# A change to a kernel

A Trainium2 kernel in raw Bass. Each change is traced through the code before it is run; then its result is given, and at the end why.

## The inputs

From the reference program:

~~~python
kernel_name = 'mk_seq_postln_d1_jaxref_r4_98ecc4'
~~~

The reference program's inputs, by name, type and shape:

~~~text
L0_attn_hidden: float32 [8, 512, 512]
L0_attn_time_decay: float32 [512]
L0_attn_time_first: float32 [512]
L0_attn_time_mix_key: float32 [1, 1, 512]
L0_attn_time_mix_value: float32 [1, 1, 512]
L0_attn_time_mix_receptance: float32 [1, 1, 512]
L0_attn_Wk: float32 [512, 512]
L0_attn_Wv: float32 [512, 512]
L0_attn_Wr: float32 [512, 512]
L0_attn_Wo: float32 [512, 512]
L0_ffn_router_w: float32 [8, 512]
L0_ffn_down_w: float32 [8, 16, 512]
L0_ffn_up_w: float32 [8, 512, 16]
~~~

## The kernel

This version passes the check below. Parts that the changes do not touch are left out, as marked.

~~~python
import math
from contextlib import ExitStack
import concourse.bass as bass
from concourse import mybir
F32 = mybir.dt.float32
F32R = mybir.dt.float32r
ALU = mybir.AluOpType
ACT = mybir.ActivationFunctionType
AX = mybir.AxisListType
NB, T, H = 8, 512, 512
C = H // 128
NT = T // 128
E, I = 8, 16
EI = E * I
HD = EI + E
U = NB * C
LAST = NB - 1
NEG = -1e38
EPS = 1e-5
NKT = 4
NRW = 8
CLIP = 22.0
E_CLIP = math.exp(-CLIP)
TABLES = "natural_log_exp_and_others"
def rwkv_moe_postln(nc, x, xt, vec, wk, wv, wr, wo, dr, up, tri, out):
    with ExitStack() as ctx:
        def sb(name, shape, dt=F32):
            return ctx.enter_context(nc.sbuf_tensor(name, shape, dt))
        def bank(name):
            return ctx.enter_context(nc.psum_tensor(name, [128, 512], F32))
        def sem(name):
            return ctx.enter_context(nc.semaphore(name))
        WKH, WKL = sb("WKH", [128, C, H], F32R), sb("WKL", [128, C, H], F32R)
        WVH, WVL = sb("WVH", [128, C, H], F32R), sb("WVL", [128, C, H], F32R)
        WRH, WRL = sb("WRH", [128, C, H], F32R), sb("WRL", [128, C, H], F32R)
        WO = sb("WO", [128, C, H])
        DR = sb("DR", [128, C, HD])
        UP = sb("UP", [128, H])
        IDN = sb("IDN", [128, 128])
        TRI = sb("TRI", [128, E * E])
        VEC = sb("VEC", [128, 5, C])
        CST = sb("CST", [128, 4, C])
        XT = sb("XT", [128, C, T + 1])
        XN = [sb(f"XN{i}", [128, NT, H]) for i in range(2)]
        D = sb("D", [128, C, T])
        KT = [sb(f"KT{i}", [128, T]) for i in range(NKT)]
        KH, KL = sb("KH", [128, C, T], F32R), sb("KL", [128, C, T], F32R)
        VH, VL = sb("VH", [128, C, T], F32R), sb("VL", [128, C, T], F32R)
        RH, RL = sb("RH", [128, C, T], F32R), sb("RL", [128, C, T], F32R)
        M = sb("M", [128, T + 1])
        EX = [sb(f"EX{i}", [128, 2, T]) for i in range(2)]
        NUM, DEN = sb("NUM", [128, T + 1]), sb("DEN", [128, T + 1])
        NU, DQ = sb("NU", [128, T]), sb("DQ", [128, T])
        SCR = sb("SCR", [128, C, T])
        RW = [sb(f"RW{i}", [128, T]) for i in range(NRW)]
        X1T = sb("X1T", [128, C, T])
        HS = [sb(f"HS{i}", [128, NT, HD]) for i in range(2)]
        AGT = sb("AGT", [128, T])
        GS = sb("GS", [128, 3, NT * E])
        GM = sb("GM", [128, 3, NT])
        SUM1, SQ1, LV1, RS1, NM1 = (sb(n + "1", [128, 3 * NT]) for n in ("SUM", "SQ", "LV", "RS", "NM"))
        ST, MV = sb("ST", [128, 5, 6]), sb("MV", [128, 5, 2])
        SUM2, SQ2, LV2, RS2, NM2 = (sb(n + "2", [128, 3 * NT]) for n in ("SUM", "SQ", "LV", "RS", "NM"))
        PK = [bank("PK0"), bank("PK1")]
        PV, PR = bank("PV"), bank("PR")
        PP, PH, PT, PU = bank("PP"), bank("PH"), bank("PT"), bank("PU")
        TD, NTD, CC, QB = (CST[:, i, :] for i in range(4))
        JUNK = SCR[:, 3, :]
        def full(b, which, c):
            if b == 0:
                early = [AGT[:, :], UP[:, :]] + [h[:, :, :].rearrange("p n h -> p (n h)")[:, 0:T] for h in HS]
                return (SCR[:, c, :], RW[C + c][:, :], early[c])[which]
            if which == 2:
                return D[:, c, :]
            return KT[(C * (2 * (b - 1) + which) + c) % NKT][:, :]
        def xn_at(t):
            b, n = divmod(t, NT)
            return XT[:, n, 1:T + 1] if b == LAST else XN[b % 2][:, n, :]
        def col(t):
            b, n = divmod(t, NT)
            i = NT * (2 if b == LAST else b % 2) + n
            return slice(i, i + 1)
        STEPS = [(b, 0, NT) for b in range(LAST)] + [(LAST, 0, NT // 2), (LAST, NT // 2, NT)]
        spare = EX[1][:, :, :].rearrange("p a t -> p (a t)")
        def step_of(t):
            b, n = divmod(t, NT)
            return b + (b == LAST and n >= NT // 2)
        class Part:
            def __init__(self, k):
# ... lines 90 to 98 left out
                self.hs = hs[:, lo:hi, :]
                self.gs = [gs[:, i, E * lo:E * hi] for i in range(3)]
                self.gm = [gm[:, i, lo:hi] for i in range(3)]
                self.agt = (DQ if tail else AGT)[:, 128 * lo:128 * hi]
                self.turned_at = ((PK[0], PH)[lo // 2] if tail else PU)[:, 0:128 * (hi - lo)]
            def tiled(self, a):
                return a.rearrange("p (n h) -> p n h", n=self.n)
        PARTS = [Part(k) for k in range(len(STEPS))]
        def tail_bank(t, *banks):
            return banks[t % NT][:, :]
        def projected_at(t):
            return tail_bank(t, PP, PT, PK[0], PH) if t // NT == LAST else PP[:, :]
        def turned_at(t):
            return tail_bank(t, PK[1], PV, PK[1], PV) if t // NT == LAST else PT[:, :]
        def x1t_at(t):
            b, n = divmod(t, NT)
            if b == LAST:
                return D[:, :, 128 * n:128 * n + 128]
            return X1T[:, 2 + t % 2, :].rearrange("p (c t) -> p c t", c=C)
        def hidden_at(t):
            return ((PR, PP)[t % 2] if t // NT == LAST else PH)[:, 0:HD]
        def up_at(t):
            return tail_bank(t, PT, PU, PK[1], PV) if t // NT == LAST else PU[:, :]
        MEASURED = [NT * (LAST - 2) + 3, NT * (LAST - 1) + 1, NT * (LAST - 1) + 3, NT * LAST + 1, NT * LAST + 3]
        def squared(t):
            return t + 1 - sum(m <= t for m in MEASURED)
        def hs_at(t):
            p = PARTS[step_of(t)]
            return p.hs[:, t - p.tiles[0], :]
        def sems(names):
            return {n: sem("s_" + n) for n in names.split()}
        q = sems("vec ws00 ws01 ws02 ws10 ws11 ws12 ws20 ws21 ws22 wo dr up tri out0 out1 out2 out3 xt0 xt1 xt2 xt3 xn0 xn1 xn2 xn3 xm0 xm1 xm2 xm3 "
                 "cm idn etd td cc hw lwk lw z0 d0 "
                 "d kt hi lo k v r kc vc rc m w rl eb ea eq den p num bb c e rr t g ln f rw "
                 "wo_ res sq1 lv1 rs1 nm1 nrp tr x1t h hc gx gm gd gr gs gw gt ge gq ga gk gg "
                 "sa se sl sg sh agd agt agc up_ res2 st2 mv2 sq2 lv2 rs2 nm2 nrm2")
        block = ctx.enter_context(nc.Block())
        SLOTS = range(U)
        def tiles_of(s):
            if s < C:
                return []
            if s < C * LAST:
                return [s - C]
            return list(range(NT * (LAST - 1), NT * LAST))[2 * (s - C * LAST):2 * (s - C * LAST) + 2]
        def batch(b):
            return 0 <= b < NB
        def gated(s):
            if s == U - 1:
                return LAST - 1
            return s // C - 2 if s % C == 1 and batch(s // C - 2) else None
        @block.sync
        def _(eng):
            def load_xt(b, c):
                if b:
                    eng.wait_ge(q["kt"], 3 * C * (b - 1) + 2 * C + c + 1)
                eng.dma_start(XT[:, c, 1:T + 1], xt[b, 128 * c:128 * c + 128, :]).then_inc(q[f"xt{c}"], 16)
            def load_xn(b, n):
                if b == LAST:
                    eng.wait_ge(q["kt"], 3 * C * NB)
                    eng.dma_start(XT[:, n, 1:T + 1], x[b, 128 * n:128 * n + 128, :]).then_inc(q[f"xt{n}"], 16)
                    return
                if b >= 2:
                    eng.wait_ge(q[f"out{n}"], 16 * (b - 1))
                eng.dma_start(XN[b % 2][:, n, :], x[b, 128 * n:128 * n + 128, :])\
                   .then_inc(q[f"x{'nm'[b % 2]}{n}"], 16)
            def store(b, n):
                eng.wait_ge(q["nrm2"], NT * b + n + 1)
                eng.dma_start(out[b, 128 * n:128 * n + 128, :], xn_at(NT * b + n)).then_inc(q[f"out{n}"], 16)
            def load_w(dst, src, s, lo=0, hi=H):
                eng.dma_start(dst[:, :, lo:hi], src.rearrange("(c p) n -> p c n", p=128)[:, :, lo:hi])\
                   .then_inc(q[s], 16)
            eng.dma_start(VEC[:, :, :], vec).then_inc(q["vec"], 16)
            for c in range(C):
                load_xt(0, c)
            for i, (lo, hi) in enumerate(((0, 128), (128, 256), (256, H))):
                load_w(X1T, wk, f"ws0{i}", lo, hi)
                load_w(XN[0], wv, f"ws1{i}", lo, hi)
                load_w(XN[1], wr, f"ws2{i}", lo, hi)
            for c in range(C):
                load_xt(1, c)
            load_w(WO, wo, "wo")
            load_w(DR, dr, "dr", 0, HD)
            eng.dma_start(TRI[:, :], tri).then_inc(q["tri"], 16)
            for i in range(2):
                eng.wait_ge(q["lw"], i + 1)
                eng.wait_ge(q["vr"[i]], C)
                for n in range(NT):
                    load_xn(i, n)
            eng.dma_start(UP[:, :], up).then_inc(q["up"], 16)
            for c in range(C):
                load_xt(2, c)
            for b in range(1, LAST):
                for n in range(2 if b >= 2 else 0):
                    store(b - 2, n)
                for n in range(2 if b >= 2 else 0):
                    load_xn(b, n)
                for c in range(C):
                    if b + 2 <= LAST:
                        load_xt(b + 2, c)
                    elif b == LAST - 1:
                        load_xn(LAST, c)
                for n in range(2, NT if b >= 2 else 0):
                    store(b - 2, n)
                for n in range(2, NT if b >= 2 else 0):
                    load_xn(b, n)
            for b in range(LAST - 2, NB):
                for n in range(NT):
                    store(b, n)
            for n in range(NT):
                eng.wait_ge(q[f"out{n}"], 16 * NB)
        @block.tensor
        def _(eng):
            def whole(dst, stage, u, which):
                o = slice(128 * u, 128 * u + 128)
                eng.wait_ge(q[f"ws{which}{min(u, 2)}"], 16)
                for c in range(C):
                    if u == 0:
                        eng.wait_ge(q["kt"], C * which + c + 1)
                    last = eng.matmul(dst[:, :], stage[:, c, o], full(0, which, c), start=(c == 0), stop=(c == C - 1))
                return last
# ... lines 219 to 237 left out
            def key(u):
                if u >= 2:
                    eng.wait_ge(q["num"], u - 1)
                last = split(PK[u % 2], (WKH, WKL), KH, KL, u, 0, "kc") if u >= C else whole(PK[u % 2], X1T, u, 0)
                last.then_inc(q["k"], 1)
            def value(u):
                eng.wait_ge(q["c"], u)
                last = split(PV, (WVH, WVL), VH, VL, u, 1, "vc") if u >= C else whole(PV, XN[0], u, 1)
                last.then_inc(q["v"], 1)
            def rec(u):
                eng.wait_ge(q["rw"], u)
                last = split(PR, (WRH, WRL), RH, RL, u, 2, "rc") if u >= C else whole(PR, XN[1], u, 2)
                last.then_inc(q["r"], 1)
            def projected(t, chunks):
                b, n = divmod(t, NT)
                for c in chunks:
                    last = eng.matmul(projected_at(t), RW[(C * b + c) % NRW][:, 128 * n:128 * n + 128], WO[:, c, :],
                                      start=(c == 0), stop=(c == C - 1))
                return last
            def project(t):
                b, n = divmod(t, NT)
                if n == 0:
                    eng.wait_ge(q["rw"], C * (b + 1))
                if t == 0:
                    eng.wait_ge(q["wo"], 16)
                else:
                    eng.wait_ge(q["res"], t)
                projected(t, range(C)).then_inc(q["wo_"], 1)
            def project_most(t):
                n = t % NT
                eng.wait_ge(q["rw"], U - 1)
                if n == 0:
                    eng.wait_ge(q["res"], NT * LAST)
                elif n == 1:
                    eng.wait_ge(q["x1t"], NT * LAST)
                elif n == 2:
                    eng.wait_ge(q["num"], U - 1)
                else:
                    eng.wait_ge(q["hc"], NT * LAST)
                projected(t, range(C - 1))
            def project_rest(t):
                eng.wait_ge(q["rw"], U)
                projected(t, range(C - 1, C)).then_inc(q["wo_"], 1)
            def turn(t):
                b, n = divmod(t, NT)
                if t == 0:
                    eng.wait_ge(q["idn"], 1)
                elif b < LAST:
                    eng.wait_ge(q["x1t"], t)
                elif n == 0:
                    eng.wait_ge(q["num"], U)
                elif n == 1:
                    eng.wait_ge(q["c"], U)
                else:
                    eng.wait_ge(q["x1t"], t - 1)
                eng.wait_ge(q["nrp"], t + 1)
                for c in range(C):
                    last = eng.transpose(turned_at(t)[:, 128 * c:128 * c + 128],
                                         xn_at(t)[:, 128 * c:128 * c + 128], IDN[:, :])
                last.then_inc(q["tr"], 1)
            def hidden(t):
                b, n = divmod(t, NT)
                if t == 0:
                    eng.wait_ge(q["dr"], 16)
                if b == LAST and n == 0:
                    eng.wait_ge(q["rw"], U)
                elif b == LAST and n == 1:
                    eng.wait_ge(q["res"], NT * LAST + 1)
                elif b == LAST:
                    eng.wait_ge(q["hc"], t - 1)
                elif t:
                    eng.wait_ge(q["hc"], t)
                eng.wait_ge(q["x1t"], t + 1)
                for c in range(C):
                    last = eng.matmul(hidden_at(t), x1t_at(t)[:, c, :], DR[:, c, :],
                                      start=(c == 0), stop=(c == C - 1))
                last.then_inc(q["h"], 1)
            def ffn_turn(k):
                p = PARTS[k]
                eng.wait_ge(q["agd"], k + 1)
                if p.b == LAST:
                    eng.wait_ge(q["res"], NT * LAST + 3 + k - LAST)
                else:
                    eng.wait_ge(q["res2"], NT * k)
                for n in range(p.n):
                    o = slice(128 * n, 128 * n + 128)
                    last = eng.transpose(p.turned_at[:, o], p.s2[:, o], IDN[:, :])
                last.then_inc(q["agt"], 1)
            def ffn_up(t):
                b, n = divmod(t, NT)
                k = step_of(t)
                o = 128 * (t - PARTS[k].tiles[0])
                if t == 0:
                    eng.wait_ge(q["up"], 16)
                eng.wait_ge(q["agc"], k + 1)
                if b == LAST and n == 0:
                    eng.wait_ge(q["res"], t + 2)
                elif b == LAST and n >= 2:
                    eng.wait_ge(q["x1t"], t + 1)
                else:
                    eng.wait_ge(q["res2"], t)
                eng.matmul(up_at(t), PARTS[k].agt[:, o:o + 128], UP[:, :],
                           start=True, stop=True).then_inc(q["up_"], 1)
            eng.wait_ge(q["z0"], 1)
            for _ in range(5):
                eng.matmul(PP[:, :], RW[0][:, 0:128], RW[0][:, :], start=True, stop=True)
            key(0)
            key(1)
            value(0)
            for s in SLOTS:
                b, j = divmod(s, C)
                t2, t3 = NT * (b - 2), NT * (b - 3)
# ... lines 350 to 352 left out
                if j == 3 and s < U - 1 and batch(b - 2):
                    ffn_up(t2 + 1)
                if j == 0 and batch(b - 3):
                    ffn_up(t3 + 3)
                if j == 0:
                    for t in now[:1]:
# ... lines 359 to 380 left out
                if j == 2 and s < U - 2 and batch(b - 2):
                    ffn_up(t2)
            t5, t6, t7 = (NT * (LAST - i) for i in (2, 1, 0))
            project_most(t7)
            hidden(t6 + 3)
            project_most(t7 + 1)
            ffn_up(t5)
            project_most(t7 + 2)
            project_most(t7 + 3)
            for n in range(NT):
                project_rest(t7 + n)
            ffn_up(t5 + 1)
            turn(t7)
            ffn_up(t5 + 2)
            turn(t7 + 1)
            hidden(t7)
            turn(t7 + 2)
            hidden(t7 + 1)
            turn(t7 + 3)
            ffn_up(t5 + 3)
            hidden(t7 + 2)
            hidden(t7 + 3)
            ffn_turn(LAST - 1)
            for n in range(NT):
                ffn_up(t6 + n)
            ffn_turn(LAST)
            ffn_up(t7)
            ffn_up(t7 + 1)
            ffn_turn(LAST + 1)
            ffn_up(t7 + 2)
            ffn_up(t7 + 3)
        @block.scalar
        def _(eng):
            eng.preload_act_table_set(TABLES)
            def act(s, *a, **k):
                eng.activation(*a, **k).then_inc(q[s], 1)
            def decay_gates(u):
                j, w, ex = u % C, PK[u % 2], EX[u % 2]
                eng.wait_ge(q["w"], u + 1)
                if u >= 2:
                    eng.wait_ge(q["num"], u - 1)
                    eng.wait_ge(q["bb"], u - 1)
                    eng.wait_ge(q["e"], u - 1)
                if u == 0:
                    eng.wait_ge(q["cc"], 2)
                act("rl", ex[:, 0, :], w[:, :], ACT.Relu, scale=-1.0)
                act("rl", ex[:, 1, :], w[:, :], ACT.Relu, bias=QB[:, j:j + 1], scale=-1.0)
                act("rl", w[:, :], w[:, :], ACT.Relu)
            def decay_exps(u):
                w, ex = PK[u % 2], EX[u % 2]
                eng.wait_ge(q["rl"], 3 * u + 1)
                act("eb", ex[:, 0, :], ex[:, 0, :], ACT.Exp, scale=-1.0)
                eng.wait_ge(q["rl"], 3 * u + 3)
                act("ea", w[:, :], w[:, :], ACT.Exp, scale=-1.0)
                act("eq", ex[:, 1, :], ex[:, 1, :], ACT.Exp, bias=CLIP, scale=-1.0)
            def receptance(u):
                eng.wait_ge(q["r"], u + 1)
                act("rr", PR[:, :], PR[:, :], ACT.Relu, bias=CLIP)
                eng.wait_ge(q["rr"], u + 1)
                act("t", PR[:, :], PR[:, :], ACT.Exp, scale=-1.0)
            def log_g(u):
                eng.wait_ge(q["g"], u + 1)
                act("ln", PR[:, :], PR[:, :], ACT.Ln, scale=math.exp(CLIP))
            def factor(u):
                eng.wait_ge(q["ln"], u + 1)
                act("f", PR[:, :], PR[:, :], ACT.Exp, scale=-1.0)
            def highs(b, which, chunks=range(C)):
                high, done, freed = ((KH, "k", "kc"), (VH, "v", "vc"), (RH, "r", "rc"))[which]
                for c in chunks:
                    eng.wait_ge(q["kt"], C * (3 * b + which) + c + 1)
                    if b > 1 and c < C - 1:
                        eng.wait_ge(q[freed], (C - 1) * (b - 2) + c + 1)
                    elif b > 1:
                        eng.wait_ge(q[done], C * b)
                    act("hi", high[:, c, :], full(b, which, c), ACT.Copy)
            def spread(t):
                eng.wait_ge(q["res"], t + 1)
                act("sq1", JUNK, xn_at(t), ACT.Square, bias=SUM1[:, col(t)], scale=-float(H),
                    accum_out=SQ1[:, col(t)])
                eng.wait_ge(q["sq1"], t + 1)
                act("lv1", LV1[:, col(t)], SQ1[:, col(t)], ACT.Ln, bias=EPS, scale=float(H) ** -3)
                eng.wait_ge(q["lv1"], t + 1)
                act("rs1", RS1[:, col(t)], LV1[:, col(t)], ACT.Exp, scale=-0.5)
            def spread2(t):
                if t in MEASURED:
                    i = MEASURED.index(t)
                    eng.wait_ge(q["mv2"], i + 1)
                    act("lv2", LV2[:, col(t)], MV[:, i, 1:2], ACT.Ln, bias=EPS)
                else:
                    eng.wait_ge(q["res2"], t + 1)
                    act("sq2", JUNK, xn_at(t), ACT.Square, bias=SUM2[:, col(t)], scale=-float(H),
                        accum_out=SQ2[:, col(t)])
                    eng.wait_ge(q["sq2"], squared(t))
                    act("lv2", LV2[:, col(t)], SQ2[:, col(t)], ACT.Ln, bias=EPS, scale=float(H) ** -3)
                eng.wait_ge(q["lv2"], t + 1)
                act("rs2", RS2[:, col(t)], LV2[:, col(t)], ACT.Exp, scale=-0.5)
            def turned(t):
                eng.wait_ge(q["tr"], t + 1)
                if t == NT * LAST:
                    eng.wait_ge(q["lo"], 3 * C * LAST)
                elif 2 <= t < NT * LAST:
                    eng.wait_ge(q["h"], t - 1)
                act("x1t", x1t_at(t), turned_at(t).rearrange("p (c t) -> p c t", c=C), ACT.Copy)
            def hidden_copy(t):
                eng.wait_ge(q["h"], t + 1)
                act("hc", hs_at(t), hidden_at(t), ACT.Copy)
            def ffn_in(k):
                p = PARTS[k]
                eng.wait_ge(q["hc"], p.tiles[-1] + 1)
                eng.wait_ge(q["agd"], min(k, LAST))
                act("sa", p.tiled(p.s1), p.hs[:, :, 0:EI], ACT.Relu, bias=CLIP)
                eng.wait_ge(q["gd"], k + 1)
                act("gx", p.gs[0], p.gs[0], ACT.Exp)
                eng.wait_ge(q["sa"], k + 1)
                act("se", p.s1, p.s1, ACT.Exp, scale=-1.0)
                eng.wait_ge(q["se"], k + 1)
                act("sl", p.s1, p.s1, ACT.Ln, bias=1.0, scale=math.exp(CLIP))
                eng.wait_ge(q["sl"], k + 1)
                act("sg", p.s1, p.s1, ACT.Exp, scale=-1.0)
            def ffn_out(k):
                p = PARTS[k]
                eng.wait_ge(q["agt"], k + 1)
                eng.wait_ge(q["up_"], NT * min(k, LAST - 1))
                act("agc", p.agt, p.turned_at, ACT.Copy)
            eng.wait_ge(q["vec"], 16)
            act("etd", NTD, VEC[:, 0, :], ACT.Exp)
            def high_weights(i):
                stage, high = ((X1T, WKH), (XN[0], WVH), (XN[1], WRH))[i]
                for n in range(3):
                    eng.wait_ge(q[f"ws{i}{n}"], 16)
                act("hw", high[:, :, :], stage[:, :, :], ACT.Copy)
# ... lines 512 to 514 left out
            for s in SLOTS:
# ... lines 516 to 546 left out
                for t in past[1:]:
                    turned(t)
                if s < U - 1:
                    decay_exps(s + 1)
# ... lines 551 to 554 left out
                if j == 0 and batch(b - 3):
                    spread2(t3 + 3)
                if j == 3 and s < U - 1 and batch(b - 2):
                    spread2(t2 + 1)
                for t in now[:1]:
                    spread(t)
                if s == 3:
                    highs(1, 2)
                for t in past[1:] if s < U - 2 else []:
                    hidden_copy(t)
            t5, t6, t7 = (NT * (LAST - i) for i in (2, 1, 0))
            ffn_in(LAST - 1)
            spread2(t5)
            spread(t7)
            spread(t7 + 1)
            spread2(t5 + 1)
            spread(t7 + 2)
            turned(t7)
            spread(t7 + 3)
            turned(t7 + 1)
            hidden_copy(t7)
            turned(t7 + 2)
            hidden_copy(t7 + 1)
            turned(t7 + 3)
            ffn_in(LAST)
            hidden_copy(t7 + 2)
            hidden_copy(t7 + 3)
            ffn_out(LAST - 1)
            spread2(t5 + 2)
            ffn_in(LAST + 1)
            spread2(t5 + 3)
            spread2(t6)
            ffn_out(LAST)
            spread2(t6 + 1)
            spread2(t6 + 2)
            ffn_out(LAST + 1)
            spread2(t6 + 3)
            for n in range(NT):
                spread2(t7 + n)
        @block.vector
        def _(eng):
            def scan_max(u):
                j = u % C
                eng.wait_ge(q["k"], u + 1)
                eng.wait_ge(q["w"], u)
                eng.tensor_tensor_scan(M[:, 1:T + 1], TD[:, j:j + 1].to_broadcast([128, T]), PK[u % 2][:, :], NEG,
                                       ALU.add, ALU.max).then_inc(q["m"], 1)
            def lead(u):
                j, pk = u % C, PK[u % 2]
                eng.wait_ge(q["m"], u + 1)
                eng.scalar_tensor_tensor(out=pk[:, :], in0=pk[:, :], scalar=NTD[:, j:j + 1],
                                         in1=M[:, 0:T], op0=ALU.add, op1=ALU.subtract).then_inc(q["w"], 1)
            def scan_den(u):
                eng.wait_ge(q["eb"], u + 1)
                eng.wait_ge(q["ea"], u + 1)
                eng.wait_ge(q["e"], u)
                eng.tensor_tensor_scan(DEN[:, 1:T + 1], PK[u % 2][:, :], EX[u % 2][:, 0, :], 0.0, ALU.mult, ALU.add)\
                   .then_inc(q["den"], 1)
            def value_kept(u):
                b = EX[u % 2][:, 0, :]
                eng.wait_ge(q["v"], u + 1)
                eng.wait_ge(q["den"], u + 1)
                eng.tensor_tensor(b, b, PV[:, :], ALU.mult).then_inc(q["p"], 1)
            def value_now(u):
                eng.wait_ge(q["eq"], u + 1)
                eng.wait_ge(q["p"], u + 1)
                eng.tensor_tensor(PV[:, :], EX[u % 2][:, 1, :], PV[:, :], ALU.mult).then_inc(q["bb"], 1)
            def scan_num(u):
                eng.wait_ge(q["p"], u + 1)
                eng.wait_ge(q["c"], u)
                eng.tensor_tensor_scan(NUM[:, 1:T + 1], PK[u % 2][:, :], EX[u % 2][:, 0, :], 0.0, ALU.mult, ALU.add)\
                   .then_inc(q["num"], 1)
            def numerator(u):
                eng.wait_ge(q["num"], u + 1)
                eng.wait_ge(q["bb"], u + 1)
                eng.wait_ge(q["rw"], u)
                eng.tensor_tensor(NU[:, :], NUM[:, 0:T], PV[:, :], ALU.add).then_inc(q["c"], 1)
            def gate(u):
                eng.wait_ge(q["e"], u + 1)
                eng.wait_ge(q["t"], u + 1)
                eng.scalar_tensor_tensor(out=PR[:, :], in0=PR[:, :], scalar=E_CLIP, in1=DQ[:, :],
                                         op0=ALU.add, op1=ALU.mult).then_inc(q["g"], 1)
            def weigh(u):
                eng.wait_ge(q["f"], u + 1)
                eng.wait_ge(q["c"], u + 1)
                if u >= NRW:
                    eng.wait_ge(q["wo_"], NT * ((u - NRW) // C + 1))
                eng.tensor_tensor(RW[u % NRW][:, :], NU[:, :], PR[:, :], ALU.mult).then_inc(q["rw"], 1)
            def mix(b, which, c):
                if b:
                    eng.wait_ge(q["d"], C // 2 + C * (b - 1) + c + 1)
                else:
                    eng.wait_ge(q["d0" if c % 2 else "d"], c // 2 + 1)
                if b and which < 2:
                    i = C * (2 * (b - 1) + which) + c
                    if i >= NKT:
                        eng.wait_ge(q["lo"], C * (3 * ((i - NKT) // (2 * C))) + (i - NKT) % (2 * C) + 1)
                eng.scalar_tensor_tensor(out=full(b, which, c), in0=D[:, c, :], scalar=VEC[:, 2 + which, c:c + 1],
                                         in1=XT[:, c, 0:T], op0=ALU.mult, op1=ALU.add).then_inc(q["kt"], 1)
            def mixes(b, which, *chunks):
                if batch(b):
                    for c in chunks:
                        mix(b, which, c)
            def residual(t):
                b, n = divmod(t, NT)
                if b == LAST:
                    eng.wait_ge(q[f"xt{n}"], 16 * (NB + 1))
                else:
                    eng.wait_ge(q[f"x{'nm'[b % 2]}{n}"], 16 * (b // 2 + 1))
                eng.wait_ge(q["wo_"], t + 1)
                eng.scalar_tensor_tensor(out=xn_at(t), in0=projected_at(t), scalar=1.0, in1=xn_at(t), op0=ALU.mult,
                                         op1=ALU.add, accum_out=SUM1[:, col(t)]).then_inc(q["res"], 1)
            def residual2(t):
                eng.wait_ge(q["up_"], t + 1)
                eng.scalar_tensor_tensor(out=xn_at(t), in0=up_at(t), scalar=1.0, in1=xn_at(t), op0=ALU.mult,
                                         op1=ALU.add, accum_out=SUM2[:, col(t)]).then_inc(q["res2"], 1)
            def moments2(t):
                i = MEASURED.index(t)
                eng.wait_ge(q["res2"], t + 1)
                eng.bn_stats(ST[:, i, :], xn_at(t)).then_inc(q["st2"], 1)
                eng.wait_ge(q["st2"], i + 1)
                eng.bn_aggr(MV[:, i, :], ST[:, i, :]).then_inc(q["mv2"], 1)
            def over(a, n):
                return a.unsqueeze(2).to_broadcast([128, n, E])
            def gate_scores(k):
                p = PARTS[k]
                eng.wait_ge(q["hc"], p.tiles[-1] + 1)
                eng.tensor_reduce(p.gm[0], p.hs[:, :, EI:HD], AX.X, ALU.max).then_inc(q["gm"], 1)
                eng.wait_ge(q["gm"], k + 1)
                eng.tensor_tensor(p.tiled(p.gs[0]), p.hs[:, :, EI:HD], over(p.gm[0], p.n), ALU.subtract)\
                   .then_inc(q["gd"], 1)
            def gate_top(k):
                p = PARTS[k]
                def pick(i):
                    return p.hs[:, :, EI:HD].unsqueeze(i).to_broadcast([128, p.n, E, E])
                gt, eq = (g.rearrange("p (n e f) -> p n e f", n=p.n, e=E) for g in (p.gt, p.eq))
                tri = TRI[:, :].rearrange("p (e f) -> p e f", e=E).unsqueeze(1).to_broadcast([128, p.n, E, E])
                if k == 0:
                    eng.wait_ge(q["tri"], 16)
                eng.wait_ge(q["agt"], min(k, LAST))
                eng.tensor_tensor(eq, pick(2), pick(3), ALU.is_equal).then_inc(q["ge"], 1)
                eng.tensor_tensor(gt, pick(2), pick(3), ALU.is_gt).then_inc(q["gt"], 1)
                eng.wait_ge(q["ge"], k + 1)
                eng.tensor_tensor(eq, eq, tri, ALU.mult).then_inc(q["gq"], 1)
                eng.wait_ge(q["gx"], k + 1)
                eng.tensor_reduce(p.gm[1], p.tiled(p.gs[0]), AX.X, ALU.add).then_inc(q["gs"], 1)
                eng.wait_ge(q["gq"], k + 1)
                eng.wait_ge(q["gt"], k + 1)
                eng.tensor_tensor(p.gt, p.gt, p.eq, ALU.add).then_inc(q["ga"], 1)
                eng.wait_ge(q["gs"], k + 1)
                eng.reciprocal(p.gm[2], p.gm[1]).then_inc(q["gr"], 1)
                eng.wait_ge(q["ga"], k + 1)
                eng.tensor_reduce(p.tiled(p.gs[2]), gt, AX.X, ALU.add).then_inc(q["gk"], 1)
                eng.wait_ge(q["gr"], k + 1)
                eng.tensor_tensor(p.tiled(p.gs[1]), p.tiled(p.gs[0]), over(p.gm[2], p.n), ALU.mult)\
                   .then_inc(q["gw"], 1)
                eng.wait_ge(q["gw"], k + 1)
                eng.wait_ge(q["gk"], k + 1)
                eng.scalar_tensor_tensor(out=p.gs[2], in0=p.gs[2], scalar=2.0, in1=p.gs[1],
                                         op0=ALU.is_lt, op1=ALU.mult).then_inc(q["gg"], 1)
            def silu(k):
                p = PARTS[k]
                eng.wait_ge(q["sg"], k + 1)
                eng.tensor_tensor(p.tiled(p.s1), p.tiled(p.s1), p.hs[:, :, 0:EI], ALU.mult).then_inc(q["sh"], 1)
                eng.wait_ge(q["sh"], k + 1)
                eng.wait_ge(q["gg"], k + 1)
                a, o = (s.rearrange("p (n i) -> p n i", i=I) for s in (p.s1, p.s2))
                eng.tensor_tensor(o, a, p.gs[2].unsqueeze(2).to_broadcast([128, p.n * E, I]), ALU.mult)\
                   .then_inc(q["agd"], 1)
# ... lines 724 to 728 left out
            eng.wait_ge(q["etd"], 1)
            eng.tensor_scalar(TD, NTD, -1.0, None, ALU.mult).then_inc(q["td"], 1)
            eng.wait_ge(q["td"], 1)
            eng.tensor_tensor(CC, TD, VEC[:, 1, :], ALU.add).then_inc(q["cc"], 1)
            eng.wait_ge(q["cc"], 1)
            eng.tensor_scalar(QB, CC, -1.0, CLIP, ALU.mult, ALU.add).then_inc(q["cc"], 1)
            def difference(c):
                eng.wait_ge(q[f"xt{c}"], 16)
                if c == 1:
                    eng.wait_ge(q["cm"], 1)
                eng.tensor_tensor(D[:, c, :], XT[:, c, 1:T + 1], XT[:, c, 0:T], ALU.subtract).then_inc(q["d0"], 1)
            def low_weights():
                eng.wait_ge(q["hw"], 1)
                eng.tensor_tensor(WKL[:, :, :], X1T[:, :, :], WKH[:, :, :].bitcast(F32), ALU.subtract)\
                   .then_inc(q["lwk"], 1)
# ... lines 744 to 752 left out
            for s in SLOTS:
# ... lines 754 to 796 left out
                if j == 2:
                    mixes(b + 1, 1, *((3,) if b else (2, 3)))
                    if s < U - 2 and batch(b - 2):
                        residual2(t2)
                if j == 3:
                    mixes(b + 1, 2, 3)
                    if s < U - 1 and batch(b - 2):
                        residual2(t2 + 2)
                if k is not None and s < U - 1:
                    silu(k)
                if s < U - 2 and gated(s + 1) is not None:
                    gate_scores(gated(s + 1))
            t5, t6, t7 = (NT * (LAST - i) for i in (2, 1, 0))
            residual2(t5)
            gate_top(LAST - 1)
            silu(LAST - 1)
            residual(t7)
            residual(t7 + 1)
            residual(t7 + 2)
            residual(t7 + 3)
            residual2(t5 + 1)
            residual2(t5 + 2)
            residual2(t5 + 3)
            gate_scores(LAST)
            moments2(t5 + 3)
            gate_top(LAST)
            gate_scores(LAST + 1)
            residual2(t6)
            silu(LAST)
            residual2(t6 + 1)
            gate_top(LAST + 1)
            moments2(t6 + 1)
            residual2(t6 + 2)
            silu(LAST + 1)
            residual2(t6 + 3)
            moments2(t6 + 3)
            residual2(t7)
            residual2(t7 + 1)
            moments2(t7 + 1)
            residual2(t7 + 2)
            residual2(t7 + 3)
            moments2(t7 + 3)
        @block.gpsimd
        def _(eng):
            def difference(b, c):
                if b == 0 and c == 0:
                    eng.wait_ge(q["cm"], 1)
                eng.wait_ge(q[f"xt{c}"], 16 * (b + 1))
                if b >= 2:
                    eng.wait_ge(q["lo"], 3 * C * (b - 2) + 2 * C + c + 1)
                eng.tensor_tensor(D[:, c, :], XT[:, c, 1:T + 1], XT[:, c, 0:T], ALU.subtract).then_inc(q["d"], 1)
            def lows(b, which, chunks=range(C)):
                hi, lo = ((KH, KL), (VH, VL), (RH, RL))[which]
                for c in chunks:
                    eng.wait_ge(q["hi"], C * (3 * (b - 1) + which) + c + 1)
                    eng.tensor_tensor(lo[:, c, :], full(b, which, c), hi[:, c, :].bitcast(F32), ALU.subtract)\
                       .then_inc(q["lo"], 1)
            def denominator(u):
                eng.wait_ge(q["den"], u + 1)
                eng.wait_ge(q["eq"], u + 1)
                eng.wait_ge(q["g"], u)
                eng.tensor_tensor(DQ[:, :], DEN[:, 0:T], EX[u % 2][:, 1, :], ALU.add).then_inc(q["e"], 1)
            def normalise(t):
                eng.wait_ge(q["rs1"], t + 1)
                eng.tensor_scalar(NM1[:, col(t)], SUM1[:, col(t)], RS1[:, col(t)], -1.0 / H, ALU.mult, ALU.mult)\
                   .then_inc(q["nm1"], 1)
                eng.wait_ge(q["nm1"], t + 1)
                eng.tensor_scalar(xn_at(t), xn_at(t), RS1[:, col(t)], NM1[:, col(t)], ALU.mult, ALU.add)\
                   .then_inc(q["nrp"], 1)
            def normalise2(t):
                i = MEASURED.index(t) if t in MEASURED else None
                total, scale = (SUM2[:, col(t)], -1.0 / H) if i is None else (MV[:, i, 0:1], -1.0)
                eng.wait_ge(q["rs2"], t + 1)
                eng.tensor_scalar(NM2[:, col(t)], total, RS2[:, col(t)], scale, ALU.mult, ALU.mult)\
                   .then_inc(q["nm2"], 1)
                eng.wait_ge(q["nm2"], t + 1)
                eng.tensor_scalar(xn_at(t), xn_at(t), RS2[:, col(t)], NM2[:, col(t)], ALU.mult, ALU.add)\
                   .then_inc(q["nrm2"], 1)
            eng.memset(XT[:, :, 0:1], 0.0).then_inc(q["cm"], 1)
# ... lines 876 to 881 left out
            def low_weights(i):
                stage, high, low = ((X1T, WKH, WKL), (XN[0], WVH, WVL), (XN[1], WRH, WRL))[i]
                eng.wait_ge(q["hw"], i + 1)
                eng.tensor_tensor(low[:, :, :], stage[:, :, :], high[:, :, :].bitcast(F32), ALU.subtract)\
                   .then_inc(q["lw"], 1)
            for s in SLOTS:
# ... lines 888 to 898 left out
                if j == 0 and batch(b - 3):
                    normalise2(t3 + 2)
                    normalise2(t3 + 3)
                if j == 2 and batch(b + 1):
                    lows(b + 1, 0)
                if s == 2:
                    low_weights(2)
                if j == 3 and batch(b + 1):
                    lows(b + 1, 1)
                if j == 3 and batch(b - 2):
                    if s < U - 1:
                        normalise2(t2)
                        normalise2(t2 + 1)
                if j == 3 and batch(b + 1):
                    lows(b + 1, 2)
                for t in now[:1]:
                    normalise(t)
            t5, t6, t7 = (NT * (LAST - i) for i in (2, 1, 0))
            normalise2(t5)
            normalise(t7)
            normalise(t7 + 1)
            normalise2(t5 + 1)
            normalise(t7 + 2)
            normalise(t7 + 3)
            normalise2(t5 + 2)
            normalise2(t5 + 3)
            for n in range(NT):
                normalise2(t6 + n)
            for n in range(NT):
                normalise2(t7 + n)
def kernel(L0_attn_hidden, L0_attn_time_decay, L0_attn_time_first, L0_attn_time_mix_key,
           L0_attn_time_mix_value, L0_attn_time_mix_receptance, L0_attn_Wk, L0_attn_Wv, L0_attn_Wr,
           L0_attn_Wo, L0_ffn_router_w, L0_ffn_down_w, L0_ffn_up_w):
    import numpy as np
    import concourse.bacc as bacc
    from concourse.bass_utils import run_bass_kernel_spmd
    x = np.ascontiguousarray(L0_attn_hidden)
    rows = [np.asarray(a).reshape(C, 128) for a in
            (L0_attn_time_decay, L0_attn_time_first, L0_attn_time_mix_key, L0_attn_time_mix_value,
             L0_attn_time_mix_receptance)]
    down = np.asarray(L0_ffn_down_w).reshape(EI, H)
    arrays = {
        "x": x,
        "xt": np.ascontiguousarray(x.transpose(0, 2, 1)),
        "vec": np.ascontiguousarray(np.stack(rows).transpose(2, 0, 1)),
        "wk": np.ascontiguousarray(L0_attn_Wk),
        "wv": np.ascontiguousarray(L0_attn_Wv),
        "wr": np.ascontiguousarray(L0_attn_Wr),
        "wo": np.ascontiguousarray(L0_attn_Wo),
        "dr": np.ascontiguousarray(np.concatenate([down, np.asarray(L0_ffn_router_w)]).T),
        "up": np.ascontiguousarray(np.asarray(L0_ffn_up_w).transpose(0, 2, 1).reshape(EI, H)),
        "tri": np.broadcast_to(np.tril(np.ones((E, E), np.float32), -1).reshape(1, E * E), (128, E * E)).copy(),
    }
    nc = bacc.Bacc("TRN2", target_bir_lowering=False, num_devices=1)
    args = [nc.dram_tensor("in_" + n, a.shape, mybir.dt.from_np(a.dtype), kind="ExternalInput").ap()
            for n, a in arrays.items()]
    out = nc.dram_tensor("out_0", (NB, T, H), F32, kind="ExternalOutput").ap()
    rwkv_moe_postln(nc, *args, out)
    r = run_bass_kernel_spmd(nc, [{"in_" + n: a for n, a in arrays.items()}], core_ids=[0])
    return r.results[0]["out_0"]
~~~

## The check

Each version is built for the chip and then run in the instruction-level simulator with its race detector on. The run must end, and the outputs must be finite and agree with the reference within bounds. A version can fail by a data race, a semaphore race, a deadlock, NaN or inf, wrong values, a read of memory that it has not written, or a refusal by the build. The simulator fills memory that was never written with NaN and refuses most reads of bytes that still belong to an earlier tile. The race detector takes semaphore waits and drains, with what follows from them, as order. Queue order serves between TensorE's matmuls and transposes, except in the row-tile case below; on another engine it does not order a compute instruction's write after an earlier compute instruction's read, whatever the distance. It also counts as data races, when nothing orders them, two engines on one PSUM bank and 32-partition quadrant, reads included; two matmuls from different row tiles of one tiling mode into one bank and quadrant; and two Pool instructions in which different Q7 cores both read or both write the same 16 partitions, the cores being counted from each operand's start partition. A wait on an engine's compute instruction covers its earlier compute instructions. Most reads of SBUF or PSUM bytes last written under another tensor's name are refused, padding included.

## Change 1, to the kernel above

~~~diff
--- before.py
+++ after.py
@@ -59,7 +59,7 @@
         GS = sb("GS", [128, 3, NT * E])
         GM = sb("GM", [128, 3, NT])
         SUM1, SQ1, LV1, RS1, NM1 = (sb(n + "1", [128, 3 * NT]) for n in ("SUM", "SQ", "LV", "RS", "NM"))
-        ST, MV = sb("ST", [128, 5, 6]), sb("MV", [128, 5, 2])
+        ST, MV = sb("ST", [128, 7, 6]), sb("MV", [128, 7, 2])
         SUM2, SQ2, LV2, RS2, NM2 = (sb(n + "2", [128, 3 * NT]) for n in ("SUM", "SQ", "LV", "RS", "NM"))
         PK = [bank("PK0"), bank("PK1")]
         PV, PR = bank("PV"), bank("PR")
@@ -118,10 +118,13 @@
         def hidden_at(t):
             return ((PR, PP)[t % 2] if t // NT == LAST else PH)[:, 0:HD]
         def up_at(t):
-            return tail_bank(t, PT, PU, PK[1], PV) if t // NT == LAST else PU[:, :]
+            if t // NT == LAST:
+                return tail_bank(t, PT, PU, PK[1], PV)
+            return tail_bank(t, PU, PR, PP, PU) if t // NT == LAST - 1 else PU[:, :]
         MEASURED = [NT * (LAST - 2) + 3, NT * (LAST - 1) + 1, NT * (LAST - 1) + 3, NT * LAST + 1, NT * LAST + 3]
-        def squared(t):
-            return t + 1 - sum(m <= t for m in MEASURED)
+        MEASURED1 = [NT * LAST + 1, NT * LAST + 3]
+        def squared(t, measured):
+            return t + 1 - sum(m <= t for m in measured)
         def hs_at(t):
             p = PARTS[step_of(t)]
             return p.hs[:, t - p.tiles[0], :]
@@ -130,7 +133,7 @@
         q = sems("vec ws00 ws01 ws02 ws10 ws11 ws12 ws20 ws21 ws22 wo dr up tri out0 out1 out2 out3 xt0 xt1 xt2 xt3 xn0 xn1 xn2 xn3 xm0 xm1 xm2 xm3 "
                  "cm idn etd td cc hw lwk lw z0 d0 "
                  "d kt hi lo k v r kc vc rc m w rl eb ea eq den p num bb c e rr t g ln f rw "
-                 "wo_ res sq1 lv1 rs1 nm1 nrp tr x1t h hc gx gm gd gr gs gw gt ge gq ga gk gg "
+                 "wo_ res st1 mv1 sq1 lv1 rs1 nm1 nrp tr x1t h hc gx gm gd gr gs gw gt ge gq ga gk gg "
                  "sa se sl sg sh agd agt agc up_ res2 st2 mv2 sq2 lv2 rs2 nm2 nrm2")
         block = ctx.enter_context(nc.Block())
         SLOTS = range(U)
@@ -334,6 +337,10 @@
                     eng.wait_ge(q["res"], t + 2)
                 elif b == LAST and n >= 2:
                     eng.wait_ge(q["x1t"], t + 1)
+                elif b == LAST - 1 and 0 < n < NT - 1:
+                    eng.wait_ge(q["hc"], NT * LAST + 2 + n)
+                elif b == LAST - 1 and n:
+                    eng.wait_ge(q["res2"], t - 2)
                 else:
                     eng.wait_ge(q["res2"], t)
                 eng.matmul(up_at(t), PARTS[k].agt[:, o:o + 128], UP[:, :],
@@ -390,23 +397,25 @@
             for n in range(NT):
                 project_rest(t7 + n)
             ffn_up(t5 + 1)
-            turn(t7)
-            ffn_up(t5 + 2)
-            turn(t7 + 1)
+            for n in range(2):
+                turn(t7 + n)
             hidden(t7)
             turn(t7 + 2)
             hidden(t7 + 1)
             turn(t7 + 3)
-            ffn_up(t5 + 3)
+            ffn_up(t5 + 2)
             hidden(t7 + 2)
             hidden(t7 + 3)
+            ffn_up(t5 + 3)
             ffn_turn(LAST - 1)
-            for n in range(NT):
-                ffn_up(t6 + n)
+            ffn_up(t6)
             ffn_turn(LAST)
+            ffn_up(t6 + 1)
             ffn_up(t7)
+            ffn_up(t6 + 2)
+            ffn_turn(LAST + 1)
+            ffn_up(t6 + 3)
             ffn_up(t7 + 1)
-            ffn_turn(LAST + 1)
             ffn_up(t7 + 2)
             ffn_up(t7 + 3)
         @block.scalar
@@ -454,11 +463,16 @@
                         eng.wait_ge(q[done], C * b)
                     act("hi", high[:, c, :], full(b, which, c), ACT.Copy)
             def spread(t):
-                eng.wait_ge(q["res"], t + 1)
-                act("sq1", JUNK, xn_at(t), ACT.Square, bias=SUM1[:, col(t)], scale=-float(H),
-                    accum_out=SQ1[:, col(t)])
-                eng.wait_ge(q["sq1"], t + 1)
-                act("lv1", LV1[:, col(t)], SQ1[:, col(t)], ACT.Ln, bias=EPS, scale=float(H) ** -3)
+                if t in MEASURED1:
+                    i = MEASURED1.index(t)
+                    eng.wait_ge(q["mv1"], i + 1)
+                    act("lv1", LV1[:, col(t)], MV[:, 5 + i, 1:2], ACT.Ln, bias=EPS)
+                else:
+                    eng.wait_ge(q["res"], t + 1)
+                    act("sq1", JUNK, xn_at(t), ACT.Square, bias=SUM1[:, col(t)], scale=-float(H),
+                        accum_out=SQ1[:, col(t)])
+                    eng.wait_ge(q["sq1"], squared(t, MEASURED1))
+                    act("lv1", LV1[:, col(t)], SQ1[:, col(t)], ACT.Ln, bias=EPS, scale=float(H) ** -3)
                 eng.wait_ge(q["lv1"], t + 1)
                 act("rs1", RS1[:, col(t)], LV1[:, col(t)], ACT.Exp, scale=-0.5)
             def spread2(t):
@@ -470,7 +484,7 @@
                     eng.wait_ge(q["res2"], t + 1)
                     act("sq2", JUNK, xn_at(t), ACT.Square, bias=SUM2[:, col(t)], scale=-float(H),
                         accum_out=SQ2[:, col(t)])
-                    eng.wait_ge(q["sq2"], squared(t))
+                    eng.wait_ge(q["sq2"], squared(t, MEASURED))
                     act("lv2", LV2[:, col(t)], SQ2[:, col(t)], ACT.Ln, bias=EPS, scale=float(H) ** -3)
                 eng.wait_ge(q["lv2"], t + 1)
                 act("rs2", RS2[:, col(t)], LV2[:, col(t)], ACT.Exp, scale=-0.5)
@@ -565,13 +579,10 @@
             t5, t6, t7 = (NT * (LAST - i) for i in (2, 1, 0))
             ffn_in(LAST - 1)
             spread2(t5)
-            spread(t7)
-            spread(t7 + 1)
-            spread2(t5 + 1)
-            spread(t7 + 2)
-            turned(t7)
-            spread(t7 + 3)
-            turned(t7 + 1)
+            for n in range(NT):
+                spread(t7 + n)
+            for n in range(2):
+                turned(t7 + n)
             hidden_copy(t7)
             turned(t7 + 2)
             hidden_copy(t7 + 1)
@@ -579,15 +590,16 @@
             ffn_in(LAST)
             hidden_copy(t7 + 2)
             hidden_copy(t7 + 3)
+            spread2(t5 + 1)
+            ffn_in(LAST + 1)
             ffn_out(LAST - 1)
             spread2(t5 + 2)
-            ffn_in(LAST + 1)
+            ffn_out(LAST)
             spread2(t5 + 3)
             spread2(t6)
-            ffn_out(LAST)
             spread2(t6 + 1)
+            ffn_out(LAST + 1)
             spread2(t6 + 2)
-            ffn_out(LAST + 1)
             spread2(t6 + 3)
             for n in range(NT):
                 spread2(t7 + n)
@@ -668,6 +680,12 @@
                 eng.wait_ge(q["up_"], t + 1)
                 eng.scalar_tensor_tensor(out=xn_at(t), in0=up_at(t), scalar=1.0, in1=xn_at(t), op0=ALU.mult,
                                          op1=ALU.add, accum_out=SUM2[:, col(t)]).then_inc(q["res2"], 1)
+            def moments(t):
+                i = MEASURED1.index(t)
+                eng.wait_ge(q["res"], t + 1)
+                eng.bn_stats(ST[:, 5 + i, :], xn_at(t)).then_inc(q["st1"], 1)
+                eng.wait_ge(q["st1"], i + 1)
+                eng.bn_aggr(MV[:, 5 + i, :], ST[:, 5 + i, :]).then_inc(q["mv1"], 1)
             def moments2(t):
                 i = MEASURED.index(t)
                 eng.wait_ge(q["res2"], t + 1)
@@ -691,7 +709,8 @@
                 tri = TRI[:, :].rearrange("p (e f) -> p e f", e=E).unsqueeze(1).to_broadcast([128, p.n, E, E])
                 if k == 0:
                     eng.wait_ge(q["tri"], 16)
-                eng.wait_ge(q["agt"], min(k, LAST))
+                if k < LAST:
+                    eng.wait_ge(q["agt"], k)
                 eng.tensor_tensor(eq, pick(2), pick(3), ALU.is_equal).then_inc(q["ge"], 1)
                 eng.tensor_tensor(gt, pick(2), pick(3), ALU.is_gt).then_inc(q["gt"], 1)
                 eng.wait_ge(q["ge"], k + 1)
@@ -812,22 +831,24 @@
             silu(LAST - 1)
             residual(t7)
             residual(t7 + 1)
+            moments(t7 + 1)
             residual(t7 + 2)
             residual(t7 + 3)
+            moments(t7 + 3)
             residual2(t5 + 1)
+            gate_scores(LAST)
+            gate_top(LAST)
             residual2(t5 + 2)
+            gate_scores(LAST + 1)
+            silu(LAST)
+            gate_top(LAST + 1)
             residual2(t5 + 3)
-            gate_scores(LAST)
+            residual2(t6)
+            silu(LAST + 1)
             moments2(t5 + 3)
-            gate_top(LAST)
-            gate_scores(LAST + 1)
-            residual2(t6)
-            silu(LAST)
             residual2(t6 + 1)
-            gate_top(LAST + 1)
             moments2(t6 + 1)
             residual2(t6 + 2)
-            silu(LAST + 1)
             residual2(t6 + 3)
             moments2(t6 + 3)
             residual2(t7)
@@ -857,8 +878,10 @@
                 eng.wait_ge(q["g"], u)
                 eng.tensor_tensor(DQ[:, :], DEN[:, 0:T], EX[u % 2][:, 1, :], ALU.add).then_inc(q["e"], 1)
             def normalise(t):
+                i = MEASURED1.index(t) if t in MEASURED1 else None
+                total, scale = (SUM1[:, col(t)], -1.0 / H) if i is None else (MV[:, 5 + i, 0:1], -1.0)
                 eng.wait_ge(q["rs1"], t + 1)
-                eng.tensor_scalar(NM1[:, col(t)], SUM1[:, col(t)], RS1[:, col(t)], -1.0 / H, ALU.mult, ALU.mult)\
+                eng.tensor_scalar(NM1[:, col(t)], total, RS1[:, col(t)], scale, ALU.mult, ALU.mult)\
                    .then_inc(q["nm1"], 1)
                 eng.wait_ge(q["nm1"], t + 1)
                 eng.tensor_scalar(xn_at(t), xn_at(t), RS1[:, col(t)], NM1[:, col(t)], ALU.mult, ALU.add)\
@@ -915,17 +938,10 @@
                     normalise(t)
             t5, t6, t7 = (NT * (LAST - i) for i in (2, 1, 0))
             normalise2(t5)
-            normalise(t7)
-            normalise(t7 + 1)
-            normalise2(t5 + 1)
-            normalise(t7 + 2)
-            normalise(t7 + 3)
-            normalise2(t5 + 2)
-            normalise2(t5 + 3)
             for n in range(NT):
-                normalise2(t6 + n)
-            for n in range(NT):
-                normalise2(t7 + n)
+                normalise(t7 + n)
+            for t in range(t5 + 1, NT * NB):
+                normalise2(t)
 def kernel(L0_attn_hidden, L0_attn_time_decay, L0_attn_time_first, L0_attn_time_mix_key,
            L0_attn_time_mix_value, L0_attn_time_mix_receptance, L0_attn_Wk, L0_attn_Wv, L0_attn_Wr,
            L0_attn_Wo, L0_ffn_router_w, L0_ffn_down_w, L0_ffn_up_w):
~~~

### Trace

1. Hunks in order.
   - ST and MV grow from 5 to 7 rows.
   - `up_at` gives batch LAST-1 the banks PU, PR, PP, PU.
   - `MEASURED1` is added, and `squared` takes a list.
   - Semaphores st1 and mv1 are added.
   - `ffn_up` gets new waits for batch 6: n=1,2 on hc, n=3 on res2.
   - The tensor tail is reordered, with ffn_up of t6 and t7 interleaved.
   - `spread` gets a measured branch; `spread2` passes MEASURED.
   - The scalar tail is reordered.
   - `moments` is added on Vector.
   - `gate_top` waits on agt only for k < LAST.
   - The vector tail is reordered.
   - `normalise` takes MV for measured tiles.
   - The Pool tail is reordered.

   Numbers: NT=4, LAST=7, t5=20, t6=24, t7=28, U=32.

2. ST/MV rows. MEASURED has five tiles, using rows 0..4. `moments` uses 5+i with i=0,1, so rows 5 and 6, which exist. Each of these two rows of ST is written by `bn_stats` before `bn_aggr`, behind `wait_ge(q["st1"], i + 1)`. The growth is a few dozen bytes. Closed.

3. Count of sq1. Tiles 0..28 and 30 take the Square branch. For t=28, `squared` gives 29 - 0 = 29, the 29th increment. For t=30 it gives 31 - 1 = 30, the 30th. lv1 is still incremented once per tile, so `wait_ge(q["lv1"], t + 1)` holds.

4. MV in `normalise`. For t=29, Pool waits rs1>=30, which follows lv1, which follows mv1>=1, so MV row 5 is complete. The mean times rs1 times -1.0 is the right shift. The in-place write of xn follows that chain, and so follows the bn_stats read. Both operands are SBUF, legal for Pool. Closed.

5. Are the new banks free of their earlier users? `hidden_at` for tiles 28..31 uses PR, PP, PR, PP.
   - `ffn_up(25)` writes PR after hc >= 28+2+1 = 31, which is the copy of tile 30, PR's last reader.
   - `ffn_up(26)` writes PP after hc>=32, the copy of tile 31 from PP.
   - `ffn_up(27)` writes PU after res2 >= 25, which is residual2(24), the reader of PU.
   - `ffn_up(29)` writes PU after res2>=29, past residual2(27).

   The write side is ordered.

6. Transposes. `ffn_turn(6)` waits agd>=7 and res2>=24; by the printed expression, a non-tail part uses PU, last read by residual2(23). `ffn_turn(7)` goes to PK[0] after res>=31, the reader of tile 30's projection. `ffn_turn(8)` goes to PH after res>=32. These waits cover the earlier readers.

7. Does the tail get as far as the new ups, or does it lock?
   - Vector: residual2(21) needs up_>=22, which PE issues after project_rest.
   - gate_scores(7) needs hc>=30. Scalar reaches hidden_copy(29) after turned(30), whose turn waits x1t>=29 and nrp>=31. Pool gives nrp after normalise2(20), which needs residual2(20).
   - PE's ffn_up(22) waits res2>=22, given before gate_scores(7). hidden(30) and hidden(31) follow, so hc reaches 32.
   - gate_top(7) needs gx>=8 from ffn_in(7), whose agd>=7 came from silu(6).
   - ffn_in(8) needs gd>=9 from gate_scores(8), after residual2(22), up_>=23.
   - residual2(23) needs up_>=24; ffn_up(23) waits res2>=23.
   - Then ffn_turn(6), ffn_out(6) and ffn_up(24) run. ffn_turn(7) has agd>=8 from silu(7), issued before residual2(23).
   - ffn_out(7) follows spread2(22) on Scalar.

   No cycle so far.

8. The dropped agt wait. `gate_top(7)` now runs before ffn_turn(6) has read part 6's s2. Whether part 7's gt, eq and s2 share bytes with part 6's is set in `Part.__init__`, partly left out. This stays undecided.

9. Which increment serves each reader? `ffn_up` increments up_ by 1, and `residual2(t)` waits `q["up_"], t + 1`, so the count names a tile only while the ups are issued in tile order. The new tensor tail issues:
   - ffn_up(24): up_ becomes 25
   - ffn_turn(7)
   - ffn_up(25): 26
   - ffn_up(28): 27
   - ffn_up(26): 28
   - ffn_turn(8)
   - ffn_up(27): 29
   - ffn_up(29): 30
   - ffn_up(30): 31
   - ffn_up(31): 32

   Before the change the order was 24, 25, 26, 27, 28, and so on. The Vector order is still 24, 25, 26, 27, 28.

10. Readers by hand. residual2(24) waits 25: right. residual2(25) waits 26, PR: right. residual2(26) waits up_>=27, which is the completion of ffn_up(28) into PT. It reads `up_at(26)` = PP, which ffn_up(26) writes as the 28th. Nothing in the wait covers that write.

11. Does another wait close it? Vector's instructions just before are residual2(25) (up_>=26), then moments2(25), waiting on res2 and st2, both Vector's own. silu(8) before that waits sg and gg, from Scalar's ffn_in(8), earlier than any of this. In the other direction, ffn_up(26) waits agc>=7 and hc>=32, neither after residual2(26). So the read of PP and the matmul into PP are unordered both ways. They are two engines on one bank and the same quadrants; the Trainium skill's PSUM page says such accesses need a semaphore guard by bank and quadrant.

12. residual2(27) is worse. It waits up_>=28, which is ffn_up(26), and reads PU, written by the 29th increment after ffn_turn(8). The only link back is `res2 >= 25`, which does not follow residual2(27). A second unordered pair. residual2(28) waits 29, beyond ffn_up(28)'s 27, and 29..31 match again.

13. Could this count as a semaphore race? All up_ increments come from TensorE matmuls in one queue, and the skill says matmuls complete in program order, so each threshold has one fixed meeter. The threshold is reliable but belongs to the wrong tile. Could values fail first? If residual2(26) reads early, it adds tile 31's stale hidden output from PP, giving finite wrong values. The missing order exists on every schedule, though, and the race detector sees it during the run.

14. Progress to that point. ffn_up(28) needs agc>=8, from ffn_out(7), which waits agt>=8 and up_>=24; both come. residual2(26) is therefore reached, with no deadlock ahead of it.

15. Weighing. The certain faults are the mismatched up_ counts for tiles 26 (PP) and 27 (PU), present on every schedule. Possible buffer reuse behind the dropped agt wait is unseen and, if real, would also be a data race. Wrong values come only behind these. The forecast is a data race, first on PP between ffn_up(26) and residual2(26) unless the unseen reuse shows earlier.

Verdict before the run: it fails with a data race (chance of passing: 3 in 100).

### Result

The version failed with a data race.

~~~text
PsumBankConflict: PSUM bank conflict (core 0): DVE READ(PP) and the earlier PE WRITE(PP) both use PSUM bank 4, partitions 0-31, and nothing orders them: the earlier instruction is PE instruction #1503 and engine DVE is only synchronized with PE instructions through #1502.
Prior Instruction I-2299 :  PE Matmult wait:S[s_hc]>=32 out=[dt.float32@PP_set:[[512, 128], [1, 512]]] in=[dt.float32@UP_set:[[512, 128], [1, 512]], dt.float32@AGT_set+256:[[512, 128], [1, 128]]] start_tensor_calc=True stop_tensor_calc=True tile_size=(128, 128) tile_position=(0, 0)  update:S[s_up_]++1
Current Instruction I-5459 : DVE TensorScalarPtr wait:S[s_up_]>=27 out=[dt.float32@XN0_set+1024:[[2048, 128], [1, 512]], dt.float32@SUM2_set+2:[[12, 128], [1, 1]]] in=[dt.float32@PP_set:[[512, 128], [1, 512]], 1, dt.float32@XN0_set+1024:[[2048, 128], [1, 512]]] op0=AluOpType.mult reverse0=False op1=AluOpType.add reverse1=False apply_transpose=False is_tensor_scalar_addr=False is_scalar_tensor_tensor=True is_tensor_tensor_scan=False negate_second_output=False  update:S[s_res2]++1
~~~

## Trying a fix

Steps 9 to 12 found it: PE #1503 is ffn_up(26) (s_hc>=32, PP), and DVE I-5459 is residual2(26) waiting s_up_>=27, met by #1502, ffn_up(28). The repair makes residual2 count in issue order: 28, 29, 27 for tiles 26, 27, 28. This keeps the interleaving.

~~~diff
--- before.py
+++ after.py
@@ -678,5 +678,6 @@
                                          op1=ALU.add, accum_out=SUM1[:, col(t)]).then_inc(q["res"], 1)
             def residual2(t):
-                eng.wait_ge(q["up_"], t + 1)
+                ahead = {NT * LAST - 2: 2, NT * LAST - 1: 2, NT * LAST: -1}
+                eng.wait_ge(q["up_"], t + ahead.get(t, 1))
                 eng.scalar_tensor_tensor(out=xn_at(t), in0=up_at(t), scalar=1.0, in1=xn_at(t), op0=ALU.mult,
                                          op1=ALU.add, accum_out=SUM2[:, col(t)]).then_inc(q["res2"], 1)
~~~

Each residual2 now waits for its own matmul, PU's second pair included. No lock should follow: ffn_up(26), ffn_turn(8) and ffn_up(27) need nothing later than residual2(24), and ffn_up(29), which needs res2>=29, is issued after them. The remaining risk is the dropped agt wait: ffn_turn(6) now follows gate_top(7) and silu(7) through res2>=24, so shared scratch in the left-out Part lines would give wrong values. That sharing seems unlikely. Chance of passing: 84 in 100.

The patched version passed the check.

The run confirms that thresholds 28, 29 and 27 serve tiles 26 to 28 without a lock; it was not run on a chip. The patch cures the fault and keeps the interleaving, but ties `ahead` to that issue order, the other place to mend. "need nothing later than residual2(24)" is false: `ffn_turn(8)` waits `agd` >= 9 from `silu(8)`, issued after it. "seems unlikely" was a guess at left-out lines; no harm showed.

## Why change 1 failed

A count on a semaphore that one engine's matmuls share names a producer only by its place in the issue order. That rule comes from the code's own counter; the PSUM page of the Trainium skill adds the guard by bank and quadrant. Before the change the ups were issued in tile order, so `t + 1` was each tile's own increment.

A chip would be harmed too: the read can take stale PP contents, or overlap the matmul and raise `PSUM_COLLISION`.

The trace in hindsight. The forecast was right. Steps 9 and 10 decided it, and step 11 closed the other routes.

Step 13 is partly false: "it adds tile 31's stale hidden output from PP". `hidden_at` covers only `[:, 0:HD]`, 136 columns; the other 376 still hold tile 28's projection. Step 11 credits `gg` to Scalar's ffn_in(8); `gate_top(8)` increments it on Vector, so it brings no order after TensorE either. Step 12's "only link back" leaves out `agd` >= 9 through ffn_turn(8), which does not follow residual2(27) either.

The result settles step 15's doubt about which race comes first: it is PP. Its claim that reuse behind the dropped wait "would also be a data race" is false for the read of part 6's `s2`: `ffn_turn(6)` waits `res2` >= 24, which follows gate_top(7) and silu(7), so overwritten bytes would give wrong values in that order. Step 12's second fault, PU for tile 27, was never reported by a run; the patched version waits for the 29th increment there. Step 8 rested on the left-out `Part.__init__`; the patched version keeps the dropped `agt` wait and passes, with no race or wrong values from it. Step 7's finding of no deadlock before the fault holds.

To carry over. When a change reorders producers that share one counting semaphore, list the increments in the new issue order and check that each consumer's threshold, or another wait before it, still covers the instruction that writes the bytes it reads.
